# A change to a kernel

A Trainium2 kernel in Tile for eight cores. Each change is traced through the code before it is run; then its result is given, and at the end why.

## The inputs

From the reference program:

~~~python
kernel_name = 'mk_prb_d1_jaxref_r4_a04eaa'
~~~

The reference program's inputs, by name, type and shape, before any split over the cores:

~~~text
L0_attn_hidden_states: bfloat16 [4, 1024, 256]
L0_attn_Wq: bfloat16 [256, 256]
L0_attn_bq: bfloat16 [256]
L0_attn_Wk: bfloat16 [256, 256]
L0_attn_bk: bfloat16 [256]
L0_attn_Wv: bfloat16 [256, 256]
L0_attn_bv: bfloat16 [256]
L0_attn_Wo: bfloat16 [256, 256]
L0_attn_bo: bfloat16 [256]
L0_attn_emb_rel_k: bfloat16 [1, 9, 16]
L0_attn_emb_rel_v: bfloat16 [1, 9, 16]
L0_ffn_gate_w: bfloat16 [256, 8]
L0_ffn_gate_b: bfloat16 [8]
L0_ffn_w1: bfloat16 [8, 256, 1024]
L0_ffn_w3: bfloat16 [8, 256, 1024]
L0_ffn_w2: bfloat16 [8, 1024, 256]
~~~

## The kernel

This version passes the check below. Parts that the changes do not touch are left out, as marked.

~~~python
import ml_dtypes
import numpy as np
import concourse.bass as bass
import concourse.dve_ops as dve_ops
from concourse import mybir
from concourse.bass import IndirectOffsetOnAxis
from concourse.libnrt import PhysicalAddress, logical_to_physical_core_id
from concourse.replica_groups import get_dma_mask_from_physical
BF = mybir.dt.bfloat16
F32 = mybir.dt.float32
I32 = mybir.dt.int32
U32 = mybir.dt.uint32
ALU = mybir.AluOpType
AF = mybir.ActivationFunctionType
AX = mybir.AxisListType
PSUM = bass.MemoryType.PSUM
DRAM = bass.MemoryType.DRAM
ENG = mybir.EngineType
def input_shard_spec():
    return {"L0_attn_hidden_states": (("core_a", "core_b"), None, None)}
def chip_route(node, src, dst):
    ps = logical_to_physical_core_id(src, node)
    pd = logical_to_physical_core_id(dst, node)
    return get_dma_mask_from_physical(ps, pd), PhysicalAddress.from_phys(pd)
def constants():
# ... lines 26 to 28 left out
    bmask = ((w[None] - p[:, None] >= 0) & (w[None] - p[:, None] <= 8)).astype(float)
# ... lines 30 to 34 left out
    hm = np.zeros((128, 2, 4))
    hm[p, (p // 16) % 2, p // 32] = 1
    hm64 = np.zeros((128, 4))
    hm64[p[:64], p[:64] // 16] = 1
    w2 = np.arange(160) - 12
    bwide = ((w2[None] - p[:, None] >= 0) & (w2[None] - p[:, None] <= 8)).astype(float)
    cb = np.concatenate([ident, bmask, upp, ones, selc.reshape(128, 256), hm.reshape(128, 8), hm64, bwide], 1)
    em = np.zeros((2, 128, 8))
    for q in range(4):
        em[0, :, 4 + q] = p <= q
        em[1, :, q] = p >= 124 + q
    mq = 0.25 * np.stack([(p // 16) % 2 == z for z in range(2)], 1)
    cf = np.concatenate([mq, np.tile(512.0 * np.arange(8), (128, 1)), np.tile(np.arange(512.0), (128, 1))], 1)
    r, c, m = np.arange(16), np.arange(16), np.arange(9)
    c9 = ((c[None, None] - r[None, :, None] + 4) % 16 == m[:, None, None]).astype(float)
    cv = np.tile(c9[:, :, None, :], (1, 1, 4, 1)).reshape(9, 1024)
    c9 = np.concatenate([c9.reshape(9, 256), cv], 1)
    b = ml_dtypes.bfloat16
    return cb.astype(b), em.astype(b), cf.astype(np.float32), c9.astype(b)
def kernel(tc, ins, outs):
    nc = tc.nc
    V, S, G, T, SP = nc.vector, nc.scalar, nc.gpsimd, nc.tensor, nc.sync
# ... lines 57 to 62 left out
    cf_d = nc.inline_tensor(cf_np, name="cf_d")
    c9_d = nc.inline_tensor(c9_np, name="c9_d")
    from contextlib import ExitStack
    with ExitStack() as ctx:
        def pool(name, bufs=1, **k):
            return ctx.enter_context(tc.tile_pool(name=name, bufs=bufs, **k))
        cst = pool("cst")
        dram = pool("dram", space=DRAM)
        wk = pool("wk", bufs=2)
        pp = pool("pp", bufs=4)
        wA = pool("wA", bufs=4)
        psS = pool("psS", bufs=3, space=PSUM)
        psO = pool("psO", bufs=1, space=PSUM)
        psM = pool("psM", bufs=1, space=PSUM)
        sched = ExitStack()
        sched.enter_context(tc.manual_schedule())
        def ct(shape, dt=BF, name=None):
            return cst.tile(shape, dt, name=name)
        def mbank(shape, dt=F32, name="mb"):
            return psM.tile(shape, dt, name=name, tag="m")
        def sbank(shape, dt=F32, name="sb"):
            return psS.tile(shape, dt, name=name, tag="s")
        cb = ct([128, 948], name="cb")
        S.dma_start(out=cb[:, 0:128], in_=cb_d[:, 0:128])
        ident, bmask = cb[:, 0:128], cb[:, 128:264]
        upp, ones = cb[:, 264:392], cb[:, 392:520]
        selc = cb[:, 520:776].rearrange("p (g m) -> p g m", g=4)
        hm = cb[:, 776:784].rearrange("p (z g) -> p z g", z=2)
        hm64 = cb[0:64, 784:788]
        bwide = cb[:, 788:948].rearrange("p (m r) -> p m r", r=16)
        wq, wk_, wv = (ct([128, 2, 256], name=n) for n in ("wq", "wk_", "wv"))
        def load_w(eng, t, nm):
            eng.dma_start(out=t[:], in_=a[nm][:, :].rearrange("(k p) f -> p k f", p=128))
        pid = SP.partition_id()
        half = SP.snap(pid % 2)
        x_sb = ct([128, 8, 256], name="x_sb")
        SP.dma_start(out=x_sb[:, 0:4, :], in_=x[0, bass.ds(half * 512, 512), :].rearrange("(k p) d -> p k d", p=128))
        SP.dma_start(out=x_sb[:, 5:8, :], in_=x[0, bass.ds(640 - half * 640, 384), :].rearrange("(k p) d -> p k d", p=128))
        SP.dma_start(out=x_sb[:, 4, :], in_=x[0, bass.ds(512 - half * 128, 128), :])
        load_w(S, wq, "Wq")
        cf = ct([128, 522], F32, name="cf")
        bqk = ct([128, 4], name="bqk")
        S.dma_start(out=bqk[:, 0:2], in_=a["bq"][:].rearrange("(g p) -> p g", p=128), allow_slow_non_contiguous=True)
        S.dma_start(out=cf[:, 0:10], in_=cf_d[:, 0:10])
        ek9 = ct([9, 8, 16], name="ek9")
        ekp = a["emb_rel_k"][0, :, :]
        S.dma_start(out=ek9[:], in_=bass.AP(ekp.tensor, ekp.offset, [[16, 9], [0, 8], [1, 16]]))
        c9 = ct([9, 1280], name="c9")
        S.dma_start(out=c9[:, 0:256], in_=c9_d[:, 0:256])
        load_w(S, wk_, "Wk")
        SP.dma_start(out=cb[:, 128:948], in_=cb_d[:, 128:948])
        SP.dma_start(out=bqk[:, 2:4], in_=a["bk"][:].rearrange("(g p) -> p g", p=128), allow_slow_non_contiguous=True)
        load_w(SP, wv, "Wv")
        emask = ct([128, 8], name="emask")
        SP.dma_start(out=emask[:], in_=em_d[bass.ds(half, 1), :, :].rearrange("o p n -> p (o n)"), allow_slow_non_contiguous=True)
        bvb = ct([128, 256], name="bvb")
        SP.dma_start(out=bvb[:], in_=a["bv"][:].partition_broadcast(128))
        gw = ct([128, 2, 8], name="gw")
        SP.dma_start(out=gw[:], in_=a["gate_w"][:, :].rearrange("(k p) e -> p k e", p=128))
        gbb = ct([128, 8], name="gbb")
        SP.dma_start(out=gbb[:], in_=a["gate_b"][:].partition_broadcast(128))
        rs_d = dram.tile([4, 64, 512], BF, name="rs_d")
        vs = ct([128, 8, 16, 17], name="vs")
        G.memset(vs[:, :, :, 16:17], 1.0)
        rsr = [ct([128, 4, 520], name=f"rsr{i}") for i in range(2)]
        for t_ in rsr:
            G.memset(t_[:, :, 0:4], 0.0)
            G.memset(t_[:, :, 516:520], 0.0)
        epst = ct([128, 1], F32, name="epst")
        V.memset(epst[:], 1e-5)
        st = ct([128, 8, 6], F32, name="st")
        mv = ct([128, 8, 2], F32, name="mv")
        rstd = ct([128, 8], F32, name="rstd")
        lnv = ct([128, 8], F32, name="lnv")
        hi = ct([128, 8, 256], name="hi")
        xT = ct([128, 2, 1024], name="xT")
        def stats(ks):
            for k in ks:
                V.bn_stats(out=st[:, k, :], in_=x_sb[:, k, :])
            for k in ks:
                V.bn_aggr(out=mv[:, k, :], in_=st[:, k, :])
            k0, k1 = min(ks), max(ks) + 1
            S.activation(out=lnv[:, k0:k1], in_=mv[:, k0:k1, 1], func=AF.Ln, bias=epst[:])
            S.activation(out=rstd[:, k0:k1], in_=lnv[:, k0:k1], func=AF.Exp, scale=-0.5)
        def normalise(ks):
            for k in ks:
                V.tensor_scalar(out=hi[:, k, :], in0=x_sb[:, k, :], scalar1=mv[:, k, 0:1], scalar2=rstd[:, k:k + 1], op0=ALU.subtract, op1=ALU.mult)
        def transposes(ks, src, dst, bank):
            n = len(ks)
            ps = bank([128, 2, n * 128], BF, name="trp")
            for i, k in enumerate(ks):
                for d in range(2):
                    T.transpose(out=ps[:, d, i * 128:(i + 1) * 128], in_=src[:, k, d * 128:(d + 1) * 128], identity=ident)
            k0 = ks[0]
            return ps, (dst[:, :, k0 * 128:(k0 + n) * 128])
        qm = ct([128, 2, 2, 512], name="qm")
        kT = ct([128, 2, 1024], name="kT")
        bqkf = ct([128, 4], F32, name="bqkf")
        def proj_q(gg, bank):
            ps = bank([128, 512], name="qps")
            for k in range(2):
                T.matmul(out=ps[:], lhsT=wq[:, k, gg * 128:(gg + 1) * 128], rhs=xT[:, k, 0:512], start=k == 0, stop=k == 1)
            for z in range(2):
                V.tensor_scalar(out=qm[:, gg, z, :], in0=ps[:], scalar1=bqkf[:, gg:gg + 1], scalar2=cf[:, z:z + 1], op0=ALU.add, op1=ALU.mult)
        def proj_k(gg, c, bank, act):
            ps = bank([128, 512], name="kps")
            for k in range(2):
                T.matmul(out=ps[:], lhsT=wk_[:, k, gg * 128:(gg + 1) * 128], rhs=xT[:, k, c * 512:(c + 1) * 512], start=k == 0, stop=k == 1)
            dst = kT[:, gg, c * 512:(c + 1) * 512]
            if act:
                S.activation(out=dst, in_=ps[:], func=AF.Identity, bias=bqkf[:, 2 + gg:3 + gg])
            else:
                V.tensor_scalar(out=dst, in0=ps[:], scalar1=bqkf[:, 2 + gg:3 + gg], scalar2=None, op0=ALU.add)
        def proj_v(ts, bank=mbank):
            ps = bank([128, len(ts), 256], name="vps")
            for i, t in enumerate(ts):
                for k in range(2):
                    T.matmul(out=ps[:, i, :], lhsT=xT[:, k, t * 128:(t + 1) * 128], rhs=wv[:, k, :], start=(i == 0 and k == 0), stop=k == 1, skip_group_check=True)
            for i, t in enumerate(ts):
                V.tensor_tensor(out=vs[:, t, :, 0:16], in0=ps[:, i, :].rearrange("p (h d) -> p h d", d=16), in1=bvb[:].rearrange("p (h d) -> p h d", d=16), op=ALU.add)
        e2 = ct([128, 256], name="e2")
        ek = ct([128, 2, 16, 4, 16], name="ek")
        def build_ek():
            ps = mbank([128, 256], name="ekps")
            T.matmul(out=ps[:], lhsT=ek9[:].rearrange("m h d -> m (h d)"), rhs=c9[:, 0:256], start=True, stop=True)
            V.tensor_copy(out=e2[:], in_=ps[:])
        def mask_ek(z):
            V.tensor_tensor(out=ek[:, z], in0=e2[:].rearrange("p (r c) -> p r c", c=16).unsqueeze(2).to_broadcast([128, 16, 4, 16]),
                            in1=hm[:, z, :].unsqueeze(1).unsqueeze(3).to_broadcast([128, 16, 4, 16]), op=ALU.mult)
        at_t = {}
        def rel_k(hg, bank=mbank):
            gg, z = hg // 2, hg % 2
            ps = bank([64, 512], name="rsps")
            for r in range(16):
                T.matmul(out=ps[:, r::16], lhsT=ek[:, z, r].rearrange("p g c -> p (g c)"), rhs=qm[:, gg, z, r::16], start=r == 0, stop=True, skip_group_check=True)
            rs = wk.tile([64, 512], BF, name="rs_sb")
            V.tensor_copy(out=rs[:], in_=ps[:])
            SP.dma_start(out=rs_d[hg], in_=rs[:])
            s = rs_d[hg]
            for J in range(8):
                SP.dma_start(out=rsr[hg % 2][16 * J:16 * J + 16, :, 4:516], in_=s.rearrange("(g c) i -> c g i", c=16))
        def rel_mask(hg):
            R = rsr[hg % 2]
            at = wk.tile([128, 4, 4, 136], BF, name="at")
            ate = wk.tile([128, 4, 8], BF, name="ate")
            for z, sl in ((0, R[:, :, 4:8]), (1, R[:, :, 512:516])):
                V.tensor_tensor(out=ate[:, :, 4 * z:4 * z + 4], in0=sl, in1=emask[:, 4 * z:4 * z + 4].unsqueeze(1).to_broadcast([128, 4, 4]), op=ALU.mult)
            for g in range(4):
                s = R[:, g, 0:136]
                V.tensor_tensor(out=at[:, g], in0=bass.AP(s.tensor, s.offset, [list(s.ap[0]), [128, 4], [1, 136]]),
                                in1=bmask.unsqueeze(1).to_broadcast([128, 4, 136]), op=ALU.mult)
            at_t[hg] = (at, ate)
        stats([0, 1, 2, 3])
        normalise([0, 1, 2, 3])
        V.tensor_copy(out=bqkf[:, 0:2], in_=bqk[:, 0:2])
        ps, dst = transposes([0, 1, 2, 3], hi, xT, sbank)
        S.activation(out=dst[:, 0], in_=ps[:, 0], func=AF.Copy)
        V.tensor_copy(out=dst[:, 1], in_=ps[:, 1])
        build_ek()
        mask_ek(0)
        stats([5, 6, 7])
        proj_q(0, sbank)
        rel_k(0)
        stats([4])
        normalise([5, 6, 7, 4])
        V.tensor_copy(out=bqkf[:, 2:4], in_=bqk[:, 2:4])
        ps, dst = transposes([4, 5, 6, 7], hi, xT, sbank)
        S.activation(out=dst[:, 0], in_=ps[:, 0], func=AF.Copy)
        V.tensor_copy(out=dst[:, 1], in_=ps[:, 1])
        proj_k(0, 1, sbank, True)
        SP.dma_start(out=cf[:, 10:522], in_=cf_d[:, 10:522])
        SP.dma_start(out=c9[:, 256:1280], in_=c9_d[:, 256:1280])
        ev9 = ct([9, 16], name="ev9")
        SP.dma_start(out=ev9[:], in_=a["emb_rel_v"][0, :, :])
        bob = ct([128, 256], name="bob")
        SP.dma_start(out=bob[:], in_=a["bo"][:].partition_broadcast(128))
        wo = ct([128, 2, 256], name="wo")
        wop = a["Wo"][:, :]
        for z in range(2):
            for g in range(4):
                SP.dma_start(out=wo[64 * z + 16 * g:64 * z + 16 * g + 16, :, :],
                             in_=bass.AP(wop.tensor, wop.offset + (32 * g + 16 * z) * 256, [[256, 16], [128 * 256, 2], [1, 256]]))
        wt = {}
        def load_w2(e):
            w2t = wA.tile([128, 8, 256], BF, name="w2t")
            SP.dma_start(out=w2t[:], in_=a["w2"][e].rearrange("(k p) f -> p k f", p=128))
            wt[e] = wt[e] + (w2t,)
        def load_expert(e):
            w1t = wA.tile([128, 2, 1024], BF, name="w1t")
            w3t = wA.tile([128, 2, 1024], BF, name="w3t")
            SP.dma_start(out=w1t[:], in_=a["w1"][e].rearrange("(k p) f -> p k f", p=128))
            SP.dma_start(out=w3t[:], in_=a["w3"][e].rearrange("(k p) f -> p k f", p=128))
            wt[e] = (w1t, w3t)
        for e in range(4):
            load_expert(e)
        for e in range(4):
            load_w2(e)
        hall = ct([128, 4, 8, 512], name="hall")
        hT = [hall[:, i] for i in range(4)]
        y_sb = ct([128, 2, 4, 256], name="y_sb")
        y_d = dram.tile([4096, 256], BF, name="y_d")
        ev2 = ct([64, 256], name="ev2")
        evt = ct([64, 16, 4, 16], name="evt")
        def build_ev():
            ps = mbank([64, 256], name="evps")
            for r in range(16):
                T.matmul(out=ps[:, r * 16:(r + 1) * 16], lhsT=c9[:, 256 + r * 64:256 + (r + 1) * 64], rhs=ev9[:], start=r == 0, stop=True, skip_group_check=True)
            V.tensor_copy(out=ev2[:], in_=ps[:])
            V.tensor_tensor(out=evt[:], in0=ev2[:].rearrange("p (r d) -> p r d", d=16).unsqueeze(2).to_broadcast([64, 16, 4, 16]),
                            in1=hm64.unsqueeze(1).unsqueeze(3).to_broadcast([64, 16, 4, 16]), op=ALU.mult)
        iot = cf[:, 10:522]
        xr = ct([128, 4, 256], F32, name="xr")
        x32 = xr
        lo = ct([128, 4, 256], name="lo")
        lT = ct([128, 2, 512], name="lT")
# ... lines 278 to 284 left out
        posb = ct([128, 5, 8], F32, name="posb")
        def gate_lo():
            for k in range(4):
                V.tensor_scalar(out=x32[:, k, :], in0=x_sb[:, k, :], scalar1=mv[:, k, 0:1], scalar2=rstd[:, k:k + 1], op0=ALU.subtract, op1=ALU.mult)
            for k in range(4):
                G.tensor_tensor(out=lo[:, k, :], in0=x32[:, k, :], in1=hi[:, k, :], op=ALU.subtract)
        def gate_tr():
            ps, dst = transposes([0, 1, 2, 3], lo, lT, mbank)
            V.tensor_copy(out=dst, in_=ps[:])
        def gate_logits():
            lgp = mbank([128, 4, 8], name="lgp")
            for tt in range(4):
# ... lines 297 to 318 left out
            e1 = ct([128, 4], F32, name="e1")
            def late():
                V.tensor_scalar(out=e1[:], in0=ed[:], scalar1=1.0, scalar2=None, op0=ALU.add)
                V.reciprocal(out=cw[:, :, 0], in_=e1[:])
                V.tensor_tensor(out=cw[:, :, 1], in0=cw[:, :, 0], in1=ed[:], op=ALU.mult)
            return late
        cni = ct([1, 3, 8], I32, name="cni")
        def gate_pos():
            pos = mbank([128, 5, 8], name="pos")
            for tt in range(5):
# ... lines 329 to 339 left out
            V.tensor_scalar(out=pm[:], in0=pm[:], scalar1=-1.0, scalar2=None, op0=ALU.add)
        def gate_index():
            ixf = ct([128, 2, 4], F32, name="ixf")
            tmp8 = ct([128, 2, 4, 8], F32, name="tmp8")
            pe5 = ct([128, 4, 8], F32, name="pe5")
            V.tensor_tensor(out=pe5[:], in0=posb[:, 0:4, :], in1=cf[:, 2:10].unsqueeze(1).to_broadcast([128, 4, 8]), op=ALU.add)
            for z in range(2):
                V.tensor_tensor(out=tmp8[:, z], in0=pe5[:], in1=oh[:, z], op=ALU.mult)
            V.tensor_reduce(out=ixf[:], in_=tmp8[:], axis=AX.X, op=ALU.add)
            V.tensor_copy(out=ixu[:], in_=ixf[:])
        sr = {}
        def load_counts(nm):
            e, et = {"pe": (T, ENG.PE), "act": (S, ENG.Activation), "dve": (V, ENG.DVE)}[nm]
            for z in range(1 if nm == "act" else 3):
                _, vals = nc.values_load_multi_w_load_instructions(cni[0:1, z, :], engines=[et], min_val=1, max_val=512, skip_runtime_bounds_check_because="n is clamped to [1, 512] on DVE")
                for i in range(8):
                    reg = e.shape_register(z * 8 + i)
                    e.move_shape([reg], [[(1, vals[i])]])
                    sr[nm, z, i] = reg
        xgt = {}
        def gather(e):
            dv = sr["dve", 0, e]
            sel = wk.tile([128, 4, 512], BF, name="sel")
            for tt in range(4):
                V.tensor_scalar(out=sel[:, tt, :].shape_from_register(dv), in0=iot.shape_from_register(dv), scalar1=pm[:, tt, e:e + 1], scalar2=None, op0=ALU.is_equal)
            xg = wA.tile([128, 2, 512], BF, name="xg")
            xgt[e] = xg
            def mm():
                dp = sr["pe", 0, e]
                for k in range(2):
                    ps = mbank([128, 512], name="gps")
                    for tt in range(4):
                        T.matmul(out=ps[:].shape_from_register(dp), lhsT=hi[:, tt, k * 128:(k + 1) * 128], rhs=sel[:, tt, :].shape_from_register(dp), start=tt == 0, stop=tt == 3)
                    V.tensor_copy(out=xg[:, k, :].shape_from_register(dv), in_=ps[:].shape_from_register(dv))
            return mm
        class FFN:
            def __init__(self, e, f2):
                self.e, self.f2 = e, f2
            def fill(self):
                dp = sr["pe", 0, self.e]
                w1t, w3t = wt[self.e][:2]
                self.p2 = []
                for ft in (2 * self.f2, 2 * self.f2 + 1):
                    p2 = sbank([128, 2, 512], name="hps")
                    for z, w in enumerate((w1t, w3t)):
                        for k in range(2):
                            T.matmul(out=p2[:, z, :].shape_from_register(dp), lhsT=w[:, k, ft * 128:(ft + 1) * 128], rhs=xgt[self.e][:, k, :].shape_from_register(dp), start=k == 0, stop=k == 1)
                    self.p2.append(p2)
            def act(self):
                da, dv = sr["act", 0, self.e], sr["dve", 0, self.e]
                for i, p2 in enumerate(self.p2):
                    sl = wk.tile([128, 512], BF, name="sl")
# ... lines 392 to 394 left out
            def post(self):
                pass
        def y_half(e, hf):
            h, w2t = hT[e % 4], wt[e][2]
            ps = mbank([128, 2, 256], name="yps")
            for i in range(2):
                s_ = 2 * hf + i
                z = (0, 1, 2, 2)[s_]
                for ft in range(8):
                    o_, r_ = ps[:, i, :], w2t[:, ft, :]
                    if z:
                        o_, r_ = o_.shape_from_register(sr["pe", z, e]), r_.shape_from_register(sr["pe", z, e])
                    T.matmul(out=o_, lhsT=h[:, ft, s_ * 128:(s_ + 1) * 128], rhs=r_, start=i == 0 and ft == 0, stop=ft == 7, skip_group_check=True)
                o_, i_ = y_sb[:, e % 2, s_, :], ps[:, i, :]
                if z:
                    o_, i_ = o_.shape_from_register(sr["dve", z, e]), i_.shape_from_register(sr["dve", z, e])
                V.tensor_copy(out=o_, in_=i_)
            if hf:
                if e < 4:
                    load_w2(e + 4)
                SP.dma_start(out=y_d[e * 512:(e + 1) * 512, :].rearrange("(s p) d -> p s d", p=128), in_=y_sb[:, e % 2])
# ... lines 416 to 418 left out
        O_t, pb_t, us_t = {}, {}, {}
        def win(t):
            w0, w1 = max(0, 128 * t - 4), min(512, 128 * t + 132)
            return w0, w1, w0 - (128 * t - 4)
        class Attn:
            def __init__(self, hg, t, first, last):
                self.hg, self.t, self.first, self.last = hg, t, first, last
                self.mid, self.end = [], []
            def fill(self):
                hg, t = self.hg, self.t
                gg, z = hg // 2, hg % 2
                self.S = [sbank([128, 2, 512], name="s_ps") for _ in range(2)]
                if t <= 4:
                    at, ate = at_t[hg]
                    for g in range(4):
                        bank = self.S[g // 2][:, g % 2, :]
                        if t < 4:
                            w0, w1, o = win(t)
                            T.matmul(out=bank[:, w0:w1], lhsT=ident, rhs=at[:, g, t, o:o + w1 - w0], start=True, stop=False, skip_group_check=True)
                        else:
                            T.matmul(out=bank[:, 0:4], lhsT=ident, rhs=ate[:, g, 0:4], start=True, stop=False, skip_group_check=True)
                            T.matmul(out=bank[:, 508:512], lhsT=ident, rhs=ate[:, g, 4:8], start=False, stop=False, skip_group_check=True)
                for g in range(4):
                    T.matmul(out=self.S[g // 2][:, g % 2, :], lhsT=kT[32 * g:32 * g + 32, gg, t * 128:(t + 1) * 128], rhs=qm[32 * g:32 * g + 32, gg, z, :],
                             start=t > 4, stop=True, tile_position=(32 * g, 0), skip_group_check=True)
            def act(self):
                hg, t = self.hg, self.t
                self.P = []
                if t <= 4 and hg not in pb_t:
                    pb_t[hg] = (wk.tile([128, 4, 4, 10, 16], BF, name="pb"), wk.tile([128, 4, 8], BF, name="pbe"))
                for u in range(2):
                    P = pp.tile([128, 2, 512], BF, name="P")
                    Pn = P[:].rearrange("p s (r m) -> p s m r", m=32)
                    S.activation(out=Pn, in_=self.S[u][:].rearrange("p s (m r) -> p s m r", r=16), func=AF.Exp)
                    self.P.append(P)
                    for s in range(2):
                        g = 2 * u + s
                        if t < 4:
                            m0, m1 = max(0, 8 * t - 1), min(32, 8 * t + 9)
                            o = m0 - (8 * t - 1)
                            n = m1 - m0
                            G.tensor_tensor(out=pb_t[hg][0][:, g, t, o:o + n, :], in0=Pn[:, s, m0:m1, :], in1=bwide[:, o:o + n, :], op=ALU.mult)
                        elif t == 4:
                            for z in range(2):
                                G.tensor_tensor(out=pb_t[hg][1][:, g, 4 * z:4 * z + 4], in0=Pn[:, s, 31 * z, 12 * z:12 * z + 4], in1=emask[:, 4 * z:4 * z + 4], op=ALU.mult)
            def post(self):
                hg, t = self.hg, self.t
                gg, z = hg // 2, hg % 2
                if self.first:
                    O_t[hg] = psO.tile([128, 4, 4, 17], F32, name="O", tag="o")
                O = O_t[hg]
                for u in range(2):
                    for s in range(2):
                        g = 2 * u + s
                        for tt in range(4):
                            T.matmul(out=O[:, tt, g, :], lhsT=self.P[u][:, s, tt * 128:(tt + 1) * 128], rhs=vs[:, t, 8 * gg + 2 * g + z, :],
                                     start=(self.first and g == 0 and tt == 0), stop=self.last, skip_group_check=True)
                    if u == 0:
                        for f in self.mid:
                            f()
                for f in self.end:
                    f()
                if self.last:
                    finish(hg)
        def u_mm(hg):
            ups = mbank([64, 512], name="ups")
            pb, pbe = pb_t[hg]
            n = 0
            for g in range(4):
                for t in range(4):
                    w0, w1, o = win(t)
                    T.matmul(out=ups[:, w0:w1], lhsT=selc[:, g, :], rhs=pb[:, g, t].rearrange("p m r -> p (m r)")[:, 12 + o:12 + o + w1 - w0], start=n == 0, stop=True, skip_group_check=True)
                    n += 1
                for z in range(2):
                    T.matmul(out=ups[:, 508 * z:508 * z + 4], lhsT=selc[:, g, :], rhs=pbe[:, g, 4 * z:4 * z + 4], start=False, stop=True, skip_group_check=True)
            us = wk.tile([64, 512], BF, name="us")
            V.tensor_copy(out=us[:], in_=ups[:])
            us_t[hg] = us
        def relv_mm(hg):
            O, us = O_t[hg], us_t[hg]
            for r in range(16):
                rr = r % 4
                T.matmul(out=O[32 * rr:32 * rr + 32, r // 4, :, 0:16], lhsT=us[:, r::16], rhs=evt[:, r].rearrange("p g d -> p (g d)"),
                         start=False, stop=True, tile_position=(0, 32 * rr), skip_group_check=True)
        def finish(hg):
            O = O_t[hg]
            V.reciprocal(out=rec[:, :, hg, :], in_=O[:, :, :, 16])
            V.tensor_tensor(out=On[:, :, hg * 64:hg * 64 + 64].rearrange("p t (h d) -> p t h d", d=16), in0=O[:, :, :, 0:16],
                            in1=rec[:, :, hg, :].unsqueeze(3).to_broadcast([128, 4, 4, 16]), op=ALU.mult)
        def o_transpose(gg, bank=mbank):
            ps = bank([128, 512], BF, name="ot")
            for tt in range(4):
                T.transpose(out=ps[:, tt * 128:(tt + 1) * 128], in_=On[:, tt, gg * 128:(gg + 1) * 128], identity=ident)
            V.tensor_copy(out=aT[:, gg, :].rearrange("p (m r) -> p r m", r=16), in_=ps[:].rearrange("p (r m) -> p r m", m=32))
        def wo_first():
            for k2 in range(2):
                ps = mbank([128, 2, 256], name="wops")
# ... lines 516 to 518 left out
                V.tensor_tensor(out=xr[:, 2 * k2:2 * k2 + 2, :], in0=ps[:], in1=xr[:, 2 * k2:2 * k2 + 2, :], op=ALU.add)
        def xr_init():
            for k in range(4):
                G.tensor_tensor(out=xr[:, k, :], in0=x_sb[:, k, :], in1=bob[:], op=ALU.add)
        yg = ct([128, 2, 4, 256], name="yg")
        def combine_gather():
            for tt in range(4):
                for z in range(2):
                    G.indirect_dma_start(out=yg[:, z, tt, :], out_offset=None, in_=y_d[:, :], in_offset=IndirectOffsetOnAxis(ap=ixu[:, z, tt:tt + 1], axis=0))
        def combine_add():
            for tt in range(4):
                for z in range(2):
                    V.scalar_tensor_tensor(out=xr[:, tt, :], in0=yg[:, z, tt, :], scalar=cw[:, tt, z:z + 1], in1=xr[:, tt, :], op0=ALU.mult, op1=ALU.add)
        orders = [[5, 6, 4, 0, 1, 2, 3, 7]] + [list(range(8))] * 3
        steps = []
        for hg in range(4):
            for i, t in enumerate(orders[hg]):
                steps.append(Attn(hg, t, i == 0, i == 7))
        box = {}
        def put(n, *fs):
            steps[n].end.extend(fs)
        def memsets(i):
            for t_ in (hT[2 * i], hT[2 * i + 1]):
                G.memset(t_, 0.0)
        proj_v([5, 6])
        put(0, lambda: proj_v([4, 0]), lambda: proj_k(0, 0, mbank, False), lambda: rel_mask(0), gate_lo)
        put(1, lambda: proj_v([1, 2]), lambda: mask_ek(1))
        put(2, lambda: proj_v([3, 7]), gate_tr)
        put(3, lambda: box.update(late=gate_logits()), lambda: rel_k(1))
        put(4, gate_pos, build_ev, lambda: G.memset(y_sb[:], 0.0), lambda: memsets(0))
        put(5, lambda: box["late"](), gate_index, lambda: load_counts("dve"), lambda: proj_q(1, mbank))
        put(6, lambda: proj_k(1, 0, mbank, False), lambda: box.update(g0=gather(0)), lambda: rel_mask(1))
        steps[7].mid.append(lambda: u_mm(0))
        put(7, lambda: relv_mm(0))
        put(8, lambda: load_counts("pe"), lambda: load_counts("act"), lambda: box["g0"](), lambda: box.update(g1=gather(1)), xr_init, lambda: memsets(1))
        put(9, lambda: box["g1"](), lambda: box.update(g2=gather(2)), lambda: proj_k(1, 1, mbank, False))
        put(10, lambda: box["g2"](), lambda: box.update(g3=gather(3)))
        put(11, lambda: box["g3"](), lambda: rel_k(2))
        for hg in (1, 2, 3):
            put(8 * hg + 5, lambda hg=hg: u_mm(hg))
            put(8 * hg + 6, lambda hg=hg: relv_mm(hg))
        put(12, lambda: box.update(g=gather(4)), lambda: y_half(0, 0))
        put(14, lambda: rel_mask(2))
        put(13, lambda: box["g"](), lambda: y_half(0, 1), lambda: box.update(g=gather(5)))
        put(14, lambda: box["g"](), lambda: y_half(1, 0), lambda: box.update(g=gather(6)))
        put(15, lambda: box["g"]())
        put(16, lambda: y_half(1, 1), lambda: o_transpose(0), lambda: box.update(g=gather(7)))
        put(17, lambda: box["g"](), lambda: y_half(2, 0), wo_first, lambda: rel_k(3))
        put(18, lambda: y_half(2, 1), lambda: rel_mask(3))
        put(19, lambda: y_half(3, 0), lambda: y_half(3, 1))
        for j in range(8):
            put(20 + j, lambda j=j: y_half(4 + j // 2, j % 2))
        put(28, combine_gather)
        put(31, combine_add)
        items = []
        for n, st_ in enumerate(steps):
            items.append(st_)
            if n in (11, 19):
                c = 0 if n == 11 else 4
                items += [FFN(e, f) for e in range(c, c + 4) for f in range(4)]
        items[0].fill()
        for i, it in enumerate(items):
            it.act()
            if i + 1 < len(items):
                items[i + 1].fill()
            it.post()
            if isinstance(it, FFN) and it.e == 3 and it.f2 == 3:
                for e in range(4, 8):
                    load_expert(e)
        mine = ct([128, 4, 256], name="mine")
        every = hall[:, 0:2].rearrange("p e f n -> p (e f n)").rearrange("p (r k d) -> p r k d", r=8, k=4)
        o_transpose(1)
        wp = sbank([128, 4, 256], name="wp")
        for k in range(4):
            T.matmul(out=wp[:, k, :], lhsT=aT[:, 1, k * 128:(k + 1) * 128], rhs=wo[:, 1, :], start=k % 2 == 0, stop=True, skip_group_check=True)
# ... lines 594 to 597 left out
        with tc.collective(replica_groups=[list(range(8))], shared_outs=[every], sems=2) as cc:
            for arm in tc.SwitchCoreId(engines=[ENG.Pool, ENG.SP], n=256):
# ... lines 600 to 602 left out
                if rank == 0:
                    SP.dma_start(out=of[0], in_=mine[:])
                    cc.wait_entry_barrier(synchronizes=[every])
                    for k2 in range(2):
                        ks = slice(2 * k2, 2 * k2 + 2)
                        n = sum(chip_route(node, base + r, base)[0].bit_count() for r in range(1, 8))
                        cc.wait_inc(cc.sems[k2], n, acquire=[every[:, :, ks]])
                        for k in (2 * k2, 2 * k2 + 1):
                            SP.dma_start(out=of[1:8, :, k, :].rearrange("r p d -> p r d"), in_=every[:, 1:8, k])
# ... lines 612 to 617 left out
~~~

## The check

Each version is built for the chip and then run in the instruction-level simulator with its race detector on. The run must end, and the outputs must be finite and agree with the reference within bounds. A version can fail by a data race, a semaphore race, a deadlock, NaN or inf, wrong values, a read of memory that it has not written, or a refusal by the build. The simulator fills memory that was never written with NaN and refuses most reads of bytes that still belong to an earlier tile. Tile gives a tile its slot at its first write; tiles of one tag take their slots in the order in which the code first writes them, while other ready work may be reordered; a deadlock over slots is found when the kernel is built. The race detector takes semaphore waits and drains, with what follows from them, as order. Queue order serves between TensorE's matmuls and transposes, except in the row-tile case below; on another engine it does not order a compute instruction's write after an earlier compute instruction's read, whatever the distance. It also counts as data races, when nothing orders them, two engines on one PSUM bank and 32-partition quadrant, reads included; two matmuls from different row tiles of one tiling mode into one bank and quadrant; and two Pool instructions in which different Q7 cores both read or both write the same 16 partitions, the cores being counted from each operand's start partition. A wait on an engine's compute instruction covers its earlier compute instructions. Most reads of SBUF or PSUM bytes last written under another tensor's name are refused, padding included.

## Change 1, to the kernel above

~~~diff
--- before.py
+++ after.py
@@ -44,7 +44,7 @@
         em[0, :, 4 + q] = p <= q
         em[1, :, q] = p >= 124 + q
     mq = 0.25 * np.stack([(p // 16) % 2 == z for z in range(2)], 1)
-    cf = np.concatenate([mq, np.tile(512.0 * np.arange(8), (128, 1)), np.tile(np.arange(512.0), (128, 1))], 1)
+    cf = np.concatenate([mq, np.tile(512.0 * np.arange(8), (128, 1)), hm.reshape(128, 8), np.tile(hm64, (1, 1)), np.tile(np.arange(512.0), (128, 1))], 1)
     r, c, m = np.arange(16), np.arange(16), np.arange(9)
     c9 = ((c[None, None] - r[None, :, None] + 4) % 16 == m[:, None, None]).astype(float)
     cv = np.tile(c9[:, :, None, :], (1, 1, 4, 1)).reshape(9, 1024)
@@ -69,7 +69,7 @@
         cst = pool("cst")
         dram = pool("dram", space=DRAM)
         wk = pool("wk", bufs=2)
-        pp = pool("pp", bufs=4)
+        pp = pool("pp", bufs=5)
         wA = pool("wA", bufs=4)
         psS = pool("psS", bufs=3, space=PSUM)
         psO = pool("psO", bufs=1, space=PSUM)
@@ -100,19 +100,19 @@
         SP.dma_start(out=x_sb[:, 5:8, :], in_=x[0, bass.ds(640 - half * 640, 384), :].rearrange("(k p) d -> p k d", p=128))
         SP.dma_start(out=x_sb[:, 4, :], in_=x[0, bass.ds(512 - half * 128, 128), :])
         load_w(S, wq, "Wq")
-        cf = ct([128, 522], F32, name="cf")
+        cf = ct([128, 534], F32, name="cf")
         bqk = ct([128, 4], name="bqk")
         S.dma_start(out=bqk[:, 0:2], in_=a["bq"][:].rearrange("(g p) -> p g", p=128), allow_slow_non_contiguous=True)
-        S.dma_start(out=cf[:, 0:10], in_=cf_d[:, 0:10])
+        S.dma_start(out=cf[:, 0:22], in_=cf_d[:, 0:22])
         ek9 = ct([9, 8, 16], name="ek9")
         ekp = a["emb_rel_k"][0, :, :]
         S.dma_start(out=ek9[:], in_=bass.AP(ekp.tensor, ekp.offset, [[16, 9], [0, 8], [1, 16]]))
         c9 = ct([9, 1280], name="c9")
         S.dma_start(out=c9[:, 0:256], in_=c9_d[:, 0:256])
         load_w(S, wk_, "Wk")
+        S.dma_start(out=bqk[:, 2:4], in_=a["bk"][:].rearrange("(g p) -> p g", p=128), allow_slow_non_contiguous=True)
+        load_w(SP, wv, "Wv")
         SP.dma_start(out=cb[:, 128:948], in_=cb_d[:, 128:948])
-        SP.dma_start(out=bqk[:, 2:4], in_=a["bk"][:].rearrange("(g p) -> p g", p=128), allow_slow_non_contiguous=True)
-        load_w(SP, wv, "Wv")
         emask = ct([128, 8], name="emask")
         SP.dma_start(out=emask[:], in_=em_d[bass.ds(half, 1), :, :].rearrange("o p n -> p (o n)"), allow_slow_non_contiguous=True)
         bvb = ct([128, 256], name="bvb")
@@ -121,13 +121,30 @@
         SP.dma_start(out=gw[:], in_=a["gate_w"][:, :].rearrange("(k p) e -> p k e", p=128))
         gbb = ct([128, 8], name="gbb")
         SP.dma_start(out=gbb[:], in_=a["gate_b"][:].partition_broadcast(128))
-        rs_d = dram.tile([4, 64, 512], BF, name="rs_d")
+        SP.dma_start(out=cf[:, 22:534], in_=cf_d[:, 22:534])
+        wt = {}
+        def load_w13(e, z):
+            t = wA.tile([128, 2, 1024], BF, name=("w1t", "w3t")[z])
+            SP.dma_start(out=t[:], in_=a[("w1", "w3")[z]][e].rearrange("(k p) f -> p k f", p=128))
+            wt[e] = wt.get(e, ()) + (t,)
+        def load_w2(e):
+            w2t = wA.tile([128, 8, 256], BF, name="w2t")
+            SP.dma_start(out=w2t[:], in_=a["w2"][e].rearrange("(k p) f -> p k f", p=128))
+            wt[e] = wt[e] + (w2t,)
+        load_w13(0, 0)
+        load_w13(0, 1)
+        load_w13(1, 0)
+        rs_d = dram.tile([4, 16, 4, 512], BF, name="rs_d")
         vs = ct([128, 8, 16, 17], name="vs")
         G.memset(vs[:, :, :, 16:17], 1.0)
-        rsr = [ct([128, 4, 520], name=f"rsr{i}") for i in range(2)]
+        rsr = [ct([128, 4 + 2048 + 4], name=f"rsr{i}") for i in range(2)]
         for t_ in rsr:
-            G.memset(t_[:, :, 0:4], 0.0)
-            G.memset(t_[:, :, 516:520], 0.0)
+            G.memset(t_[:, 0:4], 0.0)
+            G.memset(t_[:, 2052:2056], 0.0)
+        hall = ct([128, 4, 8, 512], name="hall")
+        hT = [hall[:, i] for i in range(4)]
+        y_sb = ct([128, 2, 4, 256], name="y_sb")
+        S.preload_act_table_set("natural_log_exp_and_others")
         epst = ct([128, 1], F32, name="epst")
         V.memset(epst[:], 1e-5)
         st = ct([128, 8, 6], F32, name="st")
@@ -141,12 +158,12 @@
                 V.bn_stats(out=st[:, k, :], in_=x_sb[:, k, :])
             for k in ks:
                 V.bn_aggr(out=mv[:, k, :], in_=st[:, k, :])
-            k0, k1 = min(ks), max(ks) + 1
+        def rstds(k0, k1):
             S.activation(out=lnv[:, k0:k1], in_=mv[:, k0:k1, 1], func=AF.Ln, bias=epst[:])
             S.activation(out=rstd[:, k0:k1], in_=lnv[:, k0:k1], func=AF.Exp, scale=-0.5)
-        def normalise(ks):
+        def normalise(ks, eng):
             for k in ks:
-                V.tensor_scalar(out=hi[:, k, :], in0=x_sb[:, k, :], scalar1=mv[:, k, 0:1], scalar2=rstd[:, k:k + 1], op0=ALU.subtract, op1=ALU.mult)
+                eng.tensor_scalar(out=hi[:, k, :], in0=x_sb[:, k, :], scalar1=mv[:, k, 0:1], scalar2=rstd[:, k:k + 1], op0=ALU.subtract, op1=ALU.mult)
         def transposes(ks, src, dst, bank):
             n = len(ks)
             ps = bank([128, 2, n * 128], BF, name="trp")
@@ -158,12 +175,16 @@
         qm = ct([128, 2, 2, 512], name="qm")
         kT = ct([128, 2, 1024], name="kT")
         bqkf = ct([128, 4], F32, name="bqkf")
-        def proj_q(gg, bank):
+        bqm = ct([128, 1], F32, name="bqm")
+        def proj_q(gg, bank, act=False):
             ps = bank([128, 512], name="qps")
             for k in range(2):
                 T.matmul(out=ps[:], lhsT=wq[:, k, gg * 128:(gg + 1) * 128], rhs=xT[:, k, 0:512], start=k == 0, stop=k == 1)
             for z in range(2):
-                V.tensor_scalar(out=qm[:, gg, z, :], in0=ps[:], scalar1=bqkf[:, gg:gg + 1], scalar2=cf[:, z:z + 1], op0=ALU.add, op1=ALU.mult)
+                if z and act:
+                    S.activation(out=qm[:, gg, z, :], in_=ps[:], func=AF.Identity, bias=bqm[:], scale=cf[:, 1:2])
+                else:
+                    V.tensor_scalar(out=qm[:, gg, z, :], in0=ps[:], scalar1=bqkf[:, gg:gg + 1], scalar2=cf[:, z:z + 1], op0=ALU.add, op1=ALU.mult)
         def proj_k(gg, c, bank, act):
             ps = bank([128, 512], name="kps")
             for k in range(2):
@@ -187,8 +208,8 @@
             T.matmul(out=ps[:], lhsT=ek9[:].rearrange("m h d -> m (h d)"), rhs=c9[:, 0:256], start=True, stop=True)
             V.tensor_copy(out=e2[:], in_=ps[:])
         def mask_ek(z):
-            V.tensor_tensor(out=ek[:, z], in0=e2[:].rearrange("p (r c) -> p r c", c=16).unsqueeze(2).to_broadcast([128, 16, 4, 16]),
-                            in1=hm[:, z, :].unsqueeze(1).unsqueeze(3).to_broadcast([128, 16, 4, 16]), op=ALU.mult)
+            for g in range(4):
+                V.tensor_scalar(out=ek[:, z, :, g, :], in0=e2[:].rearrange("p (r c) -> p r c", c=16), scalar1=cf[:, 10 + 4 * z + g:11 + 4 * z + g], scalar2=None, op0=ALU.mult)
         at_t = {}
         def rel_k(hg, bank=mbank):
             gg, z = hg // 2, hg % 2
@@ -197,43 +218,51 @@
                 T.matmul(out=ps[:, r::16], lhsT=ek[:, z, r].rearrange("p g c -> p (g c)"), rhs=qm[:, gg, z, r::16], start=r == 0, stop=True, skip_group_check=True)
             rs = wk.tile([64, 512], BF, name="rs_sb")
             V.tensor_copy(out=rs[:], in_=ps[:])
-            SP.dma_start(out=rs_d[hg], in_=rs[:])
+            SP.dma_start(out=rs_d[hg].rearrange("c g i -> g c i"), in_=rs[:])
             s = rs_d[hg]
-            for J in range(8):
-                SP.dma_start(out=rsr[hg % 2][16 * J:16 * J + 16, :, 4:516], in_=s.rearrange("(g c) i -> c g i", c=16))
+            SP.dma_start(out=rsr[hg % 2][:, 4:2052], in_=bass.AP(s.tensor, s.offset, [[0, 8], [2048, 16], [1, 2048]]))
         def rel_mask(hg):
             R = rsr[hg % 2]
             at = wk.tile([128, 4, 4, 136], BF, name="at")
             ate = wk.tile([128, 4, 8], BF, name="ate")
-            for z, sl in ((0, R[:, :, 4:8]), (1, R[:, :, 512:516])):
+            r4 = R[:, 4:2052].rearrange("p (g i) -> p g i", g=4)
+            for z, sl in ((0, r4[:, :, 0:4]), (1, r4[:, :, 508:512])):
                 V.tensor_tensor(out=ate[:, :, 4 * z:4 * z + 4], in0=sl, in1=emask[:, 4 * z:4 * z + 4].unsqueeze(1).to_broadcast([128, 4, 4]), op=ALU.mult)
-            for g in range(4):
-                s = R[:, g, 0:136]
-                V.tensor_tensor(out=at[:, g], in0=bass.AP(s.tensor, s.offset, [list(s.ap[0]), [128, 4], [1, 136]]),
-                                in1=bmask.unsqueeze(1).to_broadcast([128, 4, 136]), op=ALU.mult)
+            s = R[:, 0:136]
+            V.tensor_tensor(out=at[:], in0=bass.AP(s.tensor, s.offset, [list(s.ap[0]), [512, 4], [128, 4], [1, 136]]),
+                            in1=bmask.unsqueeze(1).unsqueeze(1).to_broadcast([128, 4, 4, 136]), op=ALU.mult)
             at_t[hg] = (at, ate)
         stats([0, 1, 2, 3])
-        normalise([0, 1, 2, 3])
-        V.tensor_copy(out=bqkf[:, 0:2], in_=bqk[:, 0:2])
+        rstds(0, 4)
+        stats([5, 6])
+        normalise([0, 1, 2, 3], V)
+        stats([7, 4])
+        rstds(4, 8)
+        V.tensor_copy(out=bqkf[:], in_=bqk[:])
+        V.tensor_tensor(out=bqm[:], in0=bqkf[:, 0:1], in1=cf[:, 1:2], op=ALU.mult)
+        build_ek()
         ps, dst = transposes([0, 1, 2, 3], hi, xT, sbank)
         S.activation(out=dst[:, 0], in_=ps[:, 0], func=AF.Copy)
         V.tensor_copy(out=dst[:, 1], in_=ps[:, 1])
-        build_ek()
+        normalise([5, 6], G)
+        normalise([7, 4], V)
         mask_ek(0)
-        stats([5, 6, 7])
-        proj_q(0, sbank)
+        proj_q(0, sbank, True)
+        ps, dst = transposes([4, 5, 6, 7], hi, xT, sbank)
         rel_k(0)
-        stats([4])
-        normalise([5, 6, 7, 4])
-        V.tensor_copy(out=bqkf[:, 2:4], in_=bqk[:, 2:4])
-        ps, dst = transposes([4, 5, 6, 7], hi, xT, sbank)
         S.activation(out=dst[:, 0], in_=ps[:, 0], func=AF.Copy)
         V.tensor_copy(out=dst[:, 1], in_=ps[:, 1])
         proj_k(0, 1, sbank, True)
-        SP.dma_start(out=cf[:, 10:522], in_=cf_d[:, 10:522])
+        proj_k(0, 0, sbank, True)
         SP.dma_start(out=c9[:, 256:1280], in_=c9_d[:, 256:1280])
         ev9 = ct([9, 16], name="ev9")
         SP.dma_start(out=ev9[:], in_=a["emb_rel_v"][0, :, :])
+        load_w13(1, 1)
+        for e in (2, 3):
+            load_w13(e, 0)
+            load_w13(e, 1)
+        for e in range(4):
+            load_w2(e)
         bob = ct([128, 256], name="bob")
         SP.dma_start(out=bob[:], in_=a["bo"][:].partition_broadcast(128))
         wo = ct([128, 2, 256], name="wo")
@@ -242,24 +271,6 @@
             for g in range(4):
                 SP.dma_start(out=wo[64 * z + 16 * g:64 * z + 16 * g + 16, :, :],
                              in_=bass.AP(wop.tensor, wop.offset + (32 * g + 16 * z) * 256, [[256, 16], [128 * 256, 2], [1, 256]]))
-        wt = {}
-        def load_w2(e):
-            w2t = wA.tile([128, 8, 256], BF, name="w2t")
-            SP.dma_start(out=w2t[:], in_=a["w2"][e].rearrange("(k p) f -> p k f", p=128))
-            wt[e] = wt[e] + (w2t,)
-        def load_expert(e):
-            w1t = wA.tile([128, 2, 1024], BF, name="w1t")
-            w3t = wA.tile([128, 2, 1024], BF, name="w3t")
-            SP.dma_start(out=w1t[:], in_=a["w1"][e].rearrange("(k p) f -> p k f", p=128))
-            SP.dma_start(out=w3t[:], in_=a["w3"][e].rearrange("(k p) f -> p k f", p=128))
-            wt[e] = (w1t, w3t)
-        for e in range(4):
-            load_expert(e)
-        for e in range(4):
-            load_w2(e)
-        hall = ct([128, 4, 8, 512], name="hall")
-        hT = [hall[:, i] for i in range(4)]
-        y_sb = ct([128, 2, 4, 256], name="y_sb")
         y_d = dram.tile([4096, 256], BF, name="y_d")
         ev2 = ct([64, 256], name="ev2")
         evt = ct([64, 16, 4, 16], name="evt")
@@ -268,9 +279,9 @@
             for r in range(16):
                 T.matmul(out=ps[:, r * 16:(r + 1) * 16], lhsT=c9[:, 256 + r * 64:256 + (r + 1) * 64], rhs=ev9[:], start=r == 0, stop=True, skip_group_check=True)
             V.tensor_copy(out=ev2[:], in_=ps[:])
-            V.tensor_tensor(out=evt[:], in0=ev2[:].rearrange("p (r d) -> p r d", d=16).unsqueeze(2).to_broadcast([64, 16, 4, 16]),
-                            in1=hm64.unsqueeze(1).unsqueeze(3).to_broadcast([64, 16, 4, 16]), op=ALU.mult)
-        iot = cf[:, 10:522]
+            for g in range(4):
+                V.tensor_scalar(out=evt[:, :, g, :], in0=ev2[:].rearrange("p (r d) -> p r d", d=16), scalar1=cf[0:64, 18 + g:19 + g], scalar2=None, op0=ALU.mult)
+        iot = cf[:, 22:534]
         xr = ct([128, 4, 256], F32, name="xr")
         x32 = xr
         lo = ct([128, 4, 256], name="lo")
@@ -285,7 +296,7 @@
         posb = ct([128, 5, 8], F32, name="posb")
         def gate_lo():
             for k in range(4):
-                V.tensor_scalar(out=x32[:, k, :], in0=x_sb[:, k, :], scalar1=mv[:, k, 0:1], scalar2=rstd[:, k:k + 1], op0=ALU.subtract, op1=ALU.mult)
+                G.tensor_scalar(out=x32[:, k, :], in0=x_sb[:, k, :], scalar1=mv[:, k, 0:1], scalar2=rstd[:, k:k + 1], op0=ALU.subtract, op1=ALU.mult)
             for k in range(4):
                 G.tensor_tensor(out=lo[:, k, :], in0=x32[:, k, :], in1=hi[:, k, :], op=ALU.subtract)
         def gate_tr():
@@ -348,14 +359,14 @@
             V.tensor_reduce(out=ixf[:], in_=tmp8[:], axis=AX.X, op=ALU.add)
             V.tensor_copy(out=ixu[:], in_=ixf[:])
         sr = {}
-        def load_counts(nm):
+        def load_counts(nm, z):
             e, et = {"pe": (T, ENG.PE), "act": (S, ENG.Activation), "dve": (V, ENG.DVE)}[nm]
-            for z in range(1 if nm == "act" else 3):
-                _, vals = nc.values_load_multi_w_load_instructions(cni[0:1, z, :], engines=[et], min_val=1, max_val=512, skip_runtime_bounds_check_because="n is clamped to [1, 512] on DVE")
-                for i in range(8):
-                    reg = e.shape_register(z * 8 + i)
-                    e.move_shape([reg], [[(1, vals[i])]])
-                    sr[nm, z, i] = reg
+            _, vals = nc.values_load_multi_w_load_instructions(cni[0:1, z, :], engines=[et], min_val=1, max_val=512, skip_runtime_bounds_check_because="n is clamped to [1, 512] on DVE")
+            for i0 in (0, 4):
+                regs = [e.shape_register(z * 8 + i0 + i) for i in range(4)]
+                e.move_shape(regs, [[(1, vals[i0 + i])] for i in range(4)])
+                for i in range(4):
+                    sr[nm, z, i0 + i] = regs[i]
         xgt = {}
         def gather(e):
             dv = sr["dve", 0, e]
@@ -451,16 +462,17 @@
                     Pn = P[:].rearrange("p s (r m) -> p s m r", m=32)
                     S.activation(out=Pn, in_=self.S[u][:].rearrange("p s (m r) -> p s m r", r=16), func=AF.Exp)
                     self.P.append(P)
-                    for s in range(2):
-                        g = 2 * u + s
-                        if t < 4:
-                            m0, m1 = max(0, 8 * t - 1), min(32, 8 * t + 9)
-                            o = m0 - (8 * t - 1)
-                            n = m1 - m0
-                            G.tensor_tensor(out=pb_t[hg][0][:, g, t, o:o + n, :], in0=Pn[:, s, m0:m1, :], in1=bwide[:, o:o + n, :], op=ALU.mult)
-                        elif t == 4:
-                            for z in range(2):
-                                G.tensor_tensor(out=pb_t[hg][1][:, g, 4 * z:4 * z + 4], in0=Pn[:, s, 31 * z, 12 * z:12 * z + 4], in1=emask[:, 4 * z:4 * z + 4], op=ALU.mult)
+                    gs = slice(2 * u, 2 * u + 2)
+                    E = V if u or hg == 3 else G
+                    if t < 4:
+                        m0, m1 = max(0, 8 * t - 1), min(32, 8 * t + 9)
+                        o = m0 - (8 * t - 1)
+                        n = m1 - m0
+                        E.tensor_tensor(out=pb_t[hg][0][:, gs, t, o:o + n, :], in0=Pn[:, :, m0:m1, :], in1=bwide[:, o:o + n, :].unsqueeze(1).to_broadcast([128, 2, n, 16]), op=ALU.mult)
+                    elif t == 4:
+                        for z in range(2):
+                            E.tensor_tensor(out=pb_t[hg][1][:, gs, 4 * z:4 * z + 4], in0=Pn[:, :, 31 * z, 12 * z:12 * z + 4],
+                                            in1=emask[:, 4 * z:4 * z + 4].unsqueeze(1).to_broadcast([128, 2, 4]), op=ALU.mult)
             def post(self):
                 hg, t = self.hg, self.t
                 gg, z = hg // 2, hg % 2
@@ -541,39 +553,38 @@
             for t_ in (hT[2 * i], hT[2 * i + 1]):
                 G.memset(t_, 0.0)
         proj_v([5, 6])
-        put(0, lambda: proj_v([4, 0]), lambda: proj_k(0, 0, mbank, False), lambda: rel_mask(0), gate_lo)
+        put(0, lambda: proj_v([4, 0]), gate_lo, lambda: rel_mask(0))
         put(1, lambda: proj_v([1, 2]), lambda: mask_ek(1))
-        put(2, lambda: proj_v([3, 7]), gate_tr)
-        put(3, lambda: box.update(late=gate_logits()), lambda: rel_k(1))
-        put(4, gate_pos, build_ev, lambda: G.memset(y_sb[:], 0.0), lambda: memsets(0))
-        put(5, lambda: box["late"](), gate_index, lambda: load_counts("dve"), lambda: proj_q(1, mbank))
-        put(6, lambda: proj_k(1, 0, mbank, False), lambda: box.update(g0=gather(0)), lambda: rel_mask(1))
+        put(2, lambda: proj_v([3, 7]), lambda: rel_k(1))
+        put(3, gate_tr)
+        put(4, lambda: box.update(late=gate_logits()))
+        put(5, gate_pos, lambda: box["late"](), build_ev)
+        put(6, lambda: rel_mask(1), lambda: load_counts("dve", 0), lambda: proj_q(1, mbank))
         steps[7].mid.append(lambda: u_mm(0))
-        put(7, lambda: relv_mm(0))
-        put(8, lambda: load_counts("pe"), lambda: load_counts("act"), lambda: box["g0"](), lambda: box.update(g1=gather(1)), xr_init, lambda: memsets(1))
-        put(9, lambda: box["g1"](), lambda: box.update(g2=gather(2)), lambda: proj_k(1, 1, mbank, False))
-        put(10, lambda: box["g2"](), lambda: box.update(g3=gather(3)))
-        put(11, lambda: box["g3"](), lambda: rel_k(2))
+        put(7, lambda: relv_mm(0), lambda: box.update(g0=gather(0)))
+        put(8, lambda: load_counts("pe", 0), lambda: box["g0"](), lambda: box.update(g1=gather(1)), xr_init)
+        put(9, lambda: box["g1"](), lambda: box.update(g2=gather(2)), lambda: proj_k(1, 0, mbank, False))
+        put(10, lambda: box["g2"](), lambda: box.update(g3=gather(3)), lambda: load_counts("act", 0))
+        put(11, lambda: box["g3"](), lambda: rel_k(2), lambda: proj_k(1, 1, mbank, False))
         for hg in (1, 2, 3):
             put(8 * hg + 5, lambda hg=hg: u_mm(hg))
             put(8 * hg + 6, lambda hg=hg: relv_mm(hg))
-        put(12, lambda: box.update(g=gather(4)), lambda: y_half(0, 0))
-        put(14, lambda: rel_mask(2))
-        put(13, lambda: box["g"](), lambda: y_half(0, 1), lambda: box.update(g=gather(5)))
-        put(14, lambda: box["g"](), lambda: y_half(1, 0), lambda: box.update(g=gather(6)))
-        put(15, lambda: box["g"]())
-        put(16, lambda: y_half(1, 1), lambda: o_transpose(0), lambda: box.update(g=gather(7)))
-        put(17, lambda: box["g"](), lambda: y_half(2, 0), wo_first, lambda: rel_k(3))
-        put(18, lambda: y_half(2, 1), lambda: rel_mask(3))
-        put(19, lambda: y_half(3, 0), lambda: y_half(3, 1))
-        for j in range(8):
-            put(20 + j, lambda j=j: y_half(4 + j // 2, j % 2))
-        put(28, combine_gather)
-        put(31, combine_add)
+        put(12, lambda: load_counts("pe", 1), lambda: load_counts("dve", 1), lambda: box.update(g=gather(4)), lambda: y_half(0, 0))
+        put(13, lambda: box["g"](), lambda: load_counts("pe", 2), lambda: load_counts("dve", 2), lambda: y_half(0, 1), lambda: box.update(g=gather(5)))
+        put(14, lambda: rel_mask(2), lambda: box["g"](), lambda: y_half(1, 0), lambda: box.update(g=gather(6)))
+        put(15, lambda: box["g"](), lambda: y_half(1, 1), lambda: box.update(g=gather(7)))
+        put(16, lambda: box["g"](), lambda: y_half(2, 0), lambda: o_transpose(0), gate_index)
+        put(17, lambda: y_half(2, 1), lambda: rel_k(3), lambda: y_half(3, 0))
+        put(18, wo_first, lambda: y_half(3, 1))
+        for j, n in enumerate((19, 19, 20, 20, 21, 22, 23, 23)):
+            put(n, lambda j=j: y_half(4 + j // 2, j % 2))
+        put(20, lambda: rel_mask(3))
+        put(24, combine_gather)
+        put(30, combine_add)
         items = []
         for n, st_ in enumerate(steps):
             items.append(st_)
-            if n in (11, 19):
+            if n in (11, 17):
                 c = 0 if n == 11 else 4
                 items += [FFN(e, f) for e in range(c, c + 4) for f in range(4)]
         items[0].fill()
@@ -582,9 +593,9 @@
             if i + 1 < len(items):
                 items[i + 1].fill()
             it.post()
-            if isinstance(it, FFN) and it.e == 3 and it.f2 == 3:
-                for e in range(4, 8):
-                    load_expert(e)
+            if isinstance(it, FFN) and it.e < 4 and it.f2 == 3:
+                load_w13(it.e + 4, 0)
+                load_w13(it.e + 4, 1)
         mine = ct([128, 4, 256], name="mine")
         every = hall[:, 0:2].rearrange("p e f n -> p (e f n)").rearrange("p (r k d) -> p r k d", r=8, k=4)
         o_transpose(1)
~~~

### Trace

1. The hunks in order.
   - `cf` grows from 522 to 534 fp32 columns: hm at 10:18, hm64 at 18:22, iota at 22:534.
   - `pp` gets 5 buffers.
   - The `bk` load moves to the S queue, and `load_w13` replaces `load_expert`.
   - `rs_d` becomes [4,16,4,512] and `rsr` a flat [128,2056].
   - `hall`, `hT` and `y_sb` are declared earlier, and an activation-table preload is added.
   - `rstds` is split from `stats`, and part of `normalise` goes to Pool.
   - `proj_q` gets an ACT branch with `bqm`.
   - `mask_ek` and `build_ev` become per-partition scalings.
   - `rel_k`/`rel_mask` use the flat layout.
   - `load_counts` takes z.
   - The `pb` product covers two groups, on V or G.
   - The step plan is redrawn, the second FFN block moves from after step 19 to after 17, and `load_w13` runs per expert.

2. `cf`: is hm64 legal to concatenate? hm64 is built as (128,4), so the widths are 2+8+8+4+512 = 534. `cf[:, 10+4z+g]` is hm[:, z, g], and `cf[0:64, 18+g]` is hm64. The S load writes 0:22 and the SP load 22:534, so every column read has a writer. Closed by those two DMAs.

3. Space. `pp` adds one [128,2,512] bf16 buffer, 2 KiB per partition. `cf` adds 48 bytes and `rsr` loses 48 in total. The total cannot be formed from the printed lines.

4. `rel_k`/`rel_mask`. `rs` has row 16g+c. The store view "c g i -> g c i" places it at c*2048+g*512+i. The load `[[0,8],[2048,16],[1,2048]]` gives partition 16J+c the run of all g. Reads in `rel_mask` start at 512g+128t and run 136. The last is 1536+384+136 = 2056, exactly the width, and 0:4 and 2052:2056 are memset. Do interior edges take a neighbouring group's values? `fill` trims with `win`: t=0 uses o=4, and t=3 stops at 512. So those values are dropped. The source and destination views have equal counts and the same iteration order, although their ranks differ.

5. `proj_q(0, sbank, True)`: ACT computes cf1*x + bqm with bqm = bq*cf1, which equals (x+bq)*cf1. `bqm` is written by V before use. V and ACT both read the bank of `ps`; Tile serialises two engines on one bank of one tensor. PSUM is 3 two-bank slots plus O plus m, 8 banks as before.

6. `normalise([5, 6], G)` and `gate_lo` on G read only SBUF operands, so Pool's lack of PSUM access is not touched. `rstds(4, 8)` reads mv for 4..7 after `stats([5, 6])` and `stats([7, 4])`. Written before read.

7. `load_counts`. The dve z=0 load is at step 6, after `gate_pos` in step 5. `gather(0)` is at step 7 and needs only dve z=0. pe z=0 is at step 8 before `box["g0"]()`, and act z=0 at step 10 before the FFNs after step 11. `y_half(0, 0)` at step 12 uses z=0 for s_=0 (no register) and z=1 for s_=1; both z=1 loads come earlier in that same put. z=2 is loaded in step 13 before `y_half(0, 1)`. Each key exists when indexed.

8. Does the FFN move break `hT`? Items are now step 17, FFN(4..7), step 18. `y_half(3, 1)` is in `put(18, ...)`, so `hT[3]` has by then been overwritten by FFN(7). That half covers s_=2 and 3, columns 256:512 of expert 3. Such rows matter only if expert 3 has more than 256 of 512 tokens; with top-2 of 8 the mean is 128, so they are probably never gathered. It is a real ordering change, with finite and probably unused results. `y_half(2, 1)` and `y_half(3, 0)` are in step 17, before the block.

9. Weights. After FFN(0,3), `load_w13(4, 0)` reuses the first w1t slot, whose reads are issued by then. `wt[4]` has two entries before `load_w2(4)` appends at step 13. The w2t slot of expert 0 has been read by `y_half(0, 1)`. No slot cycle appears.

10. Removed blocks. The old plan had `lambda: G.memset(y_sb[:], 0.0), lambda: memsets(0)` in `put(4` and `lambda: memsets(1)` in `put(8`. The new puts 4 and 8 contain none of these. `def memsets(i)` remains, but no printed line calls it. Where `hall` and `y_sb` are now declared, the next added line is `S.preload_act_table_set(...)`, so no clear was moved there.

11. Does anything read bytes that only those memsets wrote? The inputs of `FFN.act` come from `p2[:, z, :].shape_from_register(dp)`, so only n columns of p2 are fresh. The lines writing h are left out. Columns past n have no fresh source, and the old clear of all of `hT` fits a write of n columns.

12. `y_half` reads `lhsT=h[:, ft, s_ * 128:(s_ + 1) * 128]`, always 128 columns. In that matmul, registers shorten only `o_` and `r_`. For e=0, s_=0..3 cover columns 0:512, and n is at most 512. With 1024 assignments over 8 experts, n near 128 leaves roughly columns 128..511 unwritten. `hall` is a one-buffer constant tile, so no earlier tile owns those bytes: they hold the NaN fill. The stationary operand is thus NaN in those columns, and the output rows of `ps` become NaN.

13. Is it masked later? Those rows go by `V.tensor_copy(out=o_, in_=i_)` to `y_sb` and by DMA to `y_d`. `combine_gather` selects only assigned rows, so the final output might stay finite. The NaN has nevertheless arisen in a matmul and a copy on the way.

14. `y_sb` has the same gap. For z=1 or 2 the copy writes only the register's length, yet `in_=y_sb[:, e % 2]` is stored whole. The cleared background there is gone too.

15. `pb` products: `Pn[:, :, m0:m1, :]` is [128,2,n,16], and the broadcast `bwide` matches it. V and G write different groups of `pb`, and `u_mm` reads them later as before. `gate_index` at step 16 precedes `combine_gather` at 24.

16. Weighing. The step 8 overwrite concerns rows that are probably unused. The missing clears are met first, at `y_half(0, 0)` in step 12 or at the latest in `y_half(0, 1)`, on every schedule. The bytes were never written rather than owned by an older tile, so the forecast is NaN on the way, with a refused unwritten read as the nearest alternative.

Verdict before the run: it produces NaN or inf (chance of passing: 10 in 100).

### Result

The version read memory that it had not written, or went out of bounds.

~~~text
concourse.bass_interp.WorkerFailure: Worker process crashed during simulation: 1 (exit code 1), 2 (exit code 1), 3 (exit code 1), 4 (exit code 1), 5 (exit code 1), 6 (exit code 1), 7 (exit code 1), 8 (exit code 1)
Worker 1 raised RuntimeError: Attempt to read data for sbuf tensor hall_167 (id: 25) accessed memory that's partially uninitialized
(The other workers' errors are in this exception's `raised`, and on stderr.)
~~~

## Trying a fix

Steps 10 to 12 found this: `hall_167` in Worker 1's message is `hall`, whose clears the new plan lost. Restoring all three calls also covers step 14's `y_sb`. Step 8's overwritten `hT[3]` is mended by running `y_half(3, 1)` before the second FFN block.

~~~diff
--- before.py
+++ after.py
@@ -558,10 +558,10 @@
         put(2, lambda: proj_v([3, 7]), lambda: rel_k(1))
         put(3, gate_tr)
-        put(4, lambda: box.update(late=gate_logits()))
+        put(4, lambda: box.update(late=gate_logits()), lambda: G.memset(y_sb[:], 0.0), lambda: memsets(0))
         put(5, gate_pos, lambda: box["late"](), build_ev)
         put(6, lambda: rel_mask(1), lambda: load_counts("dve", 0), lambda: proj_q(1, mbank))
         steps[7].mid.append(lambda: u_mm(0))
         put(7, lambda: relv_mm(0), lambda: box.update(g0=gather(0)))
-        put(8, lambda: load_counts("pe", 0), lambda: box["g0"](), lambda: box.update(g1=gather(1)), xr_init)
+        put(8, lambda: load_counts("pe", 0), lambda: box["g0"](), lambda: box.update(g1=gather(1)), xr_init, lambda: memsets(1))
         put(9, lambda: box["g1"](), lambda: box.update(g2=gather(2)), lambda: proj_k(1, 0, mbank, False))
         put(10, lambda: box["g2"](), lambda: box.update(g3=gather(3)), lambda: load_counts("act", 0))
@@ -575,6 +575,6 @@
         put(15, lambda: box["g"](), lambda: y_half(1, 1), lambda: box.update(g=gather(7)))
         put(16, lambda: box["g"](), lambda: y_half(2, 0), lambda: o_transpose(0), gate_index)
-        put(17, lambda: y_half(2, 1), lambda: rel_k(3), lambda: y_half(3, 0))
-        put(18, wo_first, lambda: y_half(3, 1))
+        put(17, lambda: y_half(2, 1), lambda: rel_k(3), lambda: y_half(3, 0), lambda: y_half(3, 1))
+        put(18, wo_first)
         for j, n in enumerate((19, 19, 20, 20, 21, 22, 23, 23)):
             put(n, lambda j=j: y_half(4 + j // 2, j % 2))
~~~

All four `hT` slices are cleared by step 8, before the FFN block after step 11, and `y_sb` before its first copy in step 12. Expert 3 is now read out before FFN(7) writes its slice. No tile is added, so space is unchanged. The risk is a fault in the rest of the large change, such as wrong values or a race, that the crash hid. The repair itself adds little risk. Chance of passing: 80 in 100.

The patched version passed the check.

The run confirms the patch as a whole, on the simulator only (the patched version was not run on a chip). The clears cure the unwritten read by giving the bytes values. No run tested the move of `y_half(3, 1)` alone, and the statement that FFN(7) writes `hT[3]` rests on left-out lines of `act`. The clears put work back on Pool in steps 4 and 8; the declarations of `hall` and `y_sb` are another place.

## Why change 1 failed

The rule comes from the check's text: a version can fail by a read of memory that it has not written, as here by the matmul's read of `hall`. Before the change, the clears gave every column a value before the first `y_half`, so a write cut to n tokens left zeros behind it and not unwritten bytes.

By the code the refusal is likely a checker objection only (not run on a chip): in `lhsT.T @ rhs` a garbage stationary column reaches only its own output row, and `combine_gather` is meant to fetch assigned rows. The zeros define what is read and likely change no used value, so the restored clears likely only quiet the check.

The trace in hindsight. The forecast before the run was not right: it expected NaN, and the run was refused at the read. The cause was found, in steps 10 to 12.

The diff rewrites `mask_ek` and `build_ev`; the body of `build_ek` stays as it was, and only its call moves.

Step 3: `rsr` "loses 48 in total" is false. Each tile goes from 2080 to 2056 bf16, 48 bytes, so two lose 96.

Step 12: "the output rows of `ps` become NaN", and step 13: "The NaN has nevertheless arisen", are false. The read of `hall` is refused first. Step 16 repeats the error with "so the forecast is NaN on the way".

Step 11 rested on left-out `act` lines, and n near 128 was a guess; the message supports a short write.

Step 8 overstates the overwrite of `hT[3]`. The printed fill makes only expert 7's own n columns fresh, so a used value is likely at risk only if experts 3 and 7 both have more than 256 tokens. Its "finite" is also wrong for change 1, where without the clears the columns past both counts were never written. The patched version runs `y_half(3, 1)` before FFN(7), so that risk is gone there.

To carry over. When an edit rewrites a schedule and drops a clear, compare the register-shortened writes with the full width later read from the same tile. An unwritten tail of a matmul operand is refused at that read, even if its result is never used.
